# A change to a kernel

A Trainium2 kernel in Tile. Each change is traced through the code before it is run; then its result is given, and at the end why.

## The inputs

From the reference program:

~~~python
kernel_name = 'mk_seq_preln_d1_jaxref_r4_9ed6d1'
_drawn_inputs = setup_inputs
def setup_inputs(seed: int=0):
    np.random.seed(seed)
    _w = jnp.asarray
    def _L0_attn_setup():
        import jax, jax.numpy as jnp
        import numpy as np
        DIM = 256
        HEADS = 16
        DIM_HEAD = 64
        DIM_INNER = HEADS * DIM_HEAD
        def rms_norm(x, gamma):
            eps = 1e-12
            norm = jnp.maximum(jnp.linalg.norm(x, axis=-1, keepdims=True), eps)
            return x / norm * x.shape[-1] ** 0.5 * (gamma + 1.0)
        key = jax.random.key(seed)
        k1, k2, k3 = jax.random.split(key, 3)
        x = jax.random.normal(k1, (2, 512, DIM), dtype=jnp.float32)
        gamma = jnp.zeros((DIM,), dtype=jnp.float32)
        w_qkv = jax.random.normal(k2, (DIM, DIM_INNER * 3), dtype=jnp.float32) * DIM ** (-0.5)
        w_out = jax.random.normal(k3, (DIM_INNER, DIM), dtype=jnp.float32) * DIM_INNER ** (-0.5)
        return {'x': x, 'gamma': gamma, 'w_qkv': w_qkv, 'w_out': w_out}
    _L0_attn_in = _L0_attn_setup()
    def _L0_ffn_setup():
        import jax, jax.numpy as jnp
        import numpy as np
        NUM_EXPERTS = 8
        TOP_K = 2
        key = jax.random.key(seed)
        ks = jax.random.split(key, 4)
        B, S, H, F = (4, 1024, 256, 1024)
        x = jax.random.normal(ks[0], (B, S, H), dtype=jnp.float32)
        router_w = jax.random.normal(ks[1], (H, NUM_EXPERTS), dtype=jnp.float32) * 0.02
        w1 = jax.random.normal(ks[2], (H, F), dtype=jnp.float32) * 0.02
        b1 = jnp.zeros((F,), dtype=jnp.float32)
        w2 = jax.random.normal(ks[3], (F, H), dtype=jnp.float32) * 0.02
        b2 = jnp.zeros((H,), dtype=jnp.float32)
        return {'x': x, 'router_w': router_w, 'w1': w1, 'b1': b1, 'w2': w2, 'b2': b2}
    _L0_ffn_in = _L0_ffn_setup()
    _d = {'L0_attn_x': _L0_attn_in['x'], 'L0_attn_gamma': _L0_attn_in['gamma'], 'L0_attn_w_qkv': _L0_attn_in['w_qkv'], 'L0_attn_w_out': _L0_attn_in['w_out'], 'L0_ffn_router_w': _L0_ffn_in['router_w'], 'L0_ffn_w1': _L0_ffn_in['w1'], 'L0_ffn_b1': _L0_ffn_in['b1'], 'L0_ffn_w2': _L0_ffn_in['w2'], 'L0_ffn_b2': _L0_ffn_in['b2']}
    _x0 = _d['L0_attn_x']
    _d['L0_attn_x'] = jax.random.normal(jax.random.fold_in(jax.random.key(seed), 1), (8, 512, 256), dtype=_x0.dtype)
    del _x0
    return _d
def setup_inputs(seed=0):
    import zlib
    import numpy as np
    out = dict(_drawn_inputs(seed))
    spreads = {'L0_attn_gamma': (0.0, 0.416), 'L0_ffn_b1': (0.0, 0.1), 'L0_ffn_b2': (0.0, 0.1)}
    factors = {'L0_ffn_router_w': 8.0}
    for name, (base, spread) in spreads.items():
        noise = np.random.default_rng([zlib.crc32(name.encode()), seed]).standard_normal(out[name].shape)
        drawn = base * np.exp(spread * noise) if base else spread * noise
        out[name] = jnp.asarray(drawn.astype(out[name].dtype))
    for name, factor in factors.items():
        out[name] = (out[name] * factor).astype(out[name].dtype)
    return out
~~~

## The kernel

This version passes the check below. Parts that the changes do not touch are left out, as marked.

~~~python
from contextlib import ExitStack
from math import log
import concourse.bass as bass
import concourse.tile as tile
from concourse import mybir
from concourse.bass import ts
from concourse.masks import make_identity
from concourse._compat import with_exitstack
F32 = mybir.dt.float32
F32R = mybir.dt.float32r
F16 = mybir.dt.float16
BF16 = mybir.dt.bfloat16
U32 = mybir.dt.uint32
AF = mybir.ActivationFunctionType
ALU = mybir.AluOpType
AX = mybir.AxisListType
PSUM = bass.MemoryType.PSUM
DRAM = bass.MemoryType.DRAM
HEADS = 16
DH = 64
LN_EPS = 1e-5
NORM_EPS = 1e-12
P = 128
LAG = 6
# ... lines 25 to 34 stand in the diff
XB = 4
class Ordered:
    def __init__(self, tc, engine, on=False):
        self.tc, self.engine, self.on, self.last = tc, engine, on, None
    def __getattr__(self, name):
        method = getattr(self.engine, name)
        def issue(*args, **kw):
            i = method(*args, **kw)
            if self.on:
                if self.last is not None:
                    self.tc.add_manual_dep(
                        i.ins, self.last.name,
# ... lines 47 to 77 left out
):
    nc = Core(tc)
    nc.keep_order(True)
    B, S, D = x.shape
    INNER = HEADS * DH
    NE = router_w.shape[1]
    NF = w1.shape[1] // P
    NT = S // P
    NC = D // P
    NP = HEADS // 2
    NTA = B * NT
    const = ctx.enter_context(tc.tile_pool(name="const", bufs=1))
    stage = ctx.enter_context(tc.tile_pool(name="stage", bufs=SB))
    e_p = ctx.enter_context(tc.tile_pool(name="e", bufs=4))
    hl_p = ctx.enter_context(tc.tile_pool(name="hl", bufs=HLB))
    o_p = ctx.enter_context(tc.tile_pool(name="o", bufs=2))
    work = ctx.enter_context(tc.tile_pool(name="work", bufs=1))
    vt_p = ctx.enter_context(tc.tile_pool(name="vt", bufs=1))
    small = ctx.enter_context(tc.tile_pool(name="small", bufs=1))
    stat = ctx.enter_context(tc.tile_pool(name="stat", bufs=1))
    tiny = ctx.enter_context(tc.tile_pool(name="tiny", bufs=3))
# ... lines 99 to 103 left out
    def load_x(b, queues=(nc.sync,)):
        xs[b] = const.tile([P, NT, D], F32, tag="x", name=f"x{b}", bufs=XB)
        for i, q in enumerate(queues):
            rows = ts(i, NT // len(queues))
            q.dma_start(out=xs[b][:, rows, :], in_=xr[b][:, rows, :])
    def load_x_piece(b, t):
        if t == 0:
            xs[b] = const.tile([P, NT, D], F32, tag="x", name=f"x{b}", bufs=XB)
        nc.sync.dma_start(out=xs[b][:, t, :], in_=xr[b][:, t, :])
    def staged(name, src, eng, shape=(NC, 512)):
        t = stage.tile([P, *shape], F32, tag="stage", name=name)
        eng.dma_start(out=t, in_=src)
        return t
    wqkv_r = w_qkv.rearrange("(c p) f -> p c f", p=P)
    load_x(0, (nc.sync, nc.scalar))
    gam = small.tile([P, NC], F32, name="gam")
    nc.sync.dma_start(out=gam, in_=gamma.rearrange("(c p) -> p c", p=P))
# ... lines 121 to 130 stand in the diff
    def load_small():
        nc.sync.dma_start(out=w_r, in_=router_w.rearrange("(c p) e -> p c e", p=P))
        nc.sync.dma_start(out=b_1, in_=b1.rearrange("(c p) -> p c", p=P))
        nc.sync.dma_start(out=b_2, in_=b2.partition_broadcast(P))
    ident = const.tile([P, P], F32, name="ident")
    make_identity(tc.nc, ident)
    halves = small.tile([P, 2, NT], F32, name="halves")
    nc.vector.memset(halves[:, 0, :], -0.5)
    nc.vector.memset(halves[:, 1, :], 0.5)
    ones = const.tile([P, P], F32, name="ones")
    nc.vector.memset(ones, 1.0)
    gam1 = small.tile([P, NC], F32, name="gam1")
    first = small.tile([P, 1], F32, name="first")
    nc.scalar.activation(first, ones[:, 0:1], AF.Exp)
    wqk = [const.tile([P, NC, 2, INNER], F16, name=f"wqk{i}") for i in range(2)]
    wr = small.tile([P, NC, 2 * NE], F16, name="wr")
    w1s = const.tile([P, 2, NC, NF * P], F16, name="w1s")
    w2s = const.tile([P, 2, NF, D], F16, name="w2s")
    def split(hi, lo, src, f, eng=nc.scalar):
        if eng is nc.scalar:
            eng.activation(hi, src, AF.Copy, scale=f)
        else:
            eng.tensor_scalar(hi, src, f, None, ALU.mult)
# ... lines 154 to 167 stand in the diff
            accum_out=sums[name][:, col[0], col[1] : col[1] + 1],
        )
    def new_sums(name, k, m):
        sums[name] = stat.tile([P, k, m], F32, name=f"sums_{name}")
    def total(name):
        _, k, m = sums[name].shape
        pn = bank("pn")
        nc.tensor.matmul(
            pn[:, 0 : k * m], ones, sums[name].rearrange("p k m -> p (k m)"), start=True, stop=True
        )
        return pn[:, 0 : k * m].rearrange("p (k m) -> p k m", m=m), [
            pn[:, 128 * i : 128 * i + k] for i in range(1, 4)
        ]
    def added(pn):
        nc.vector.tensor_reduce(pn[1][0], pn[0], AX.X, ALU.add)
        return pn[1][0]
    def powers(name, pn):
        v, (n, u, s) = nc.vector, pn[1]
        u, s = u.bitcast(U32), s.bitcast(U32)
        v.tensor_scalar(n, n, 1e-30, 1e36, ALU.max, ALU.min)
        v.tensor_scalar(u, n.bitcast(U32), 23, None, ALU.logical_shift_right)
        v.tensor_scalar(u, u, 3, None, ALU.add)
        v.tensor_scalar(u, u, 1, None, ALU.logical_shift_right)
        v.tensor_scalar(s, u, -1, 202, ALU.mult, ALU.add)
        out = stat.tile([P, n.shape[1]], U32, name=f"s_{name}")
        v.tensor_scalar(out, s, 23, None, ALU.logical_shift_left)
        return out.bitcast(F32), u, s
    def inverses(name, u, s):
        v = nc.vector
        v.tensor_scalar(s, u, 52, None, ALU.add)
        si = stat.tile(list(u.shape), U32, name=f"si_{name}")
        v.tensor_scalar(si, s, 23, None, ALU.logical_shift_left)
        return si.bitcast(F32)
# ... lines 201 to 211 stand in the diff
        s, u, z = powers(f"qk{half}", n2)
        powers_of["qk", half] = s
        def rest():
            ab = stat.tile([P, 2], U32, name=f"ab_{half}")
            w = stat.tile([P, 1], U32, name=f"w_{half}")
            v.tensor_copy(w, u[:, 1:2])
            v.tensor_tensor(z[:, 0:1], u[:, 0:1], w, ALU.add)
            v.tensor_scalar(z[:, 0:1], z[:, 0:1], 101, 254, ALU.add, ALU.min)
            v.tensor_scalar(w, z[:, 0:1], 1, None, ALU.logical_shift_right)
            v.tensor_tensor(u[:, 0:1], z[:, 0:1], w, ALU.subtract)
            v.tensor_scalar(ab[:, 0:1], u[:, 0:1], 23, None, ALU.logical_shift_left)
# ... lines 223 to 239 stand in the diff
        m = added(n2)
        b2 = stat.tile([P, 1], F32, name="b2_w")
        v.tensor_scalar(m, m, 1e34, None, ALU.min)
        v.tensor_scalar(b2, m[:, 1:2], 2.0, None, ALU.mult)
        v.scalar_tensor_tensor(m[:, 1:2], m[:, 0:1], 512.0, b2, ALU.mult, ALU.add)
        s, u, z = powers("w", n2)
        si = inverses("w", u, z)
        f = stat.tile([P, 1], F32, name="f_w")
        v.tensor_tensor(f, si[:, 1:2], si[:, 2:3], ALU.mult)
        factors["w1"], factors["1/w1"] = s[:, 0:1], si[:, 0:1]
        factors["h"], factors["w2"], factors["1/hw2"] = s[:, 1:2], s[:, 2:3], f
    x2d = [dram.tile([P, NT, D], F32, tag=f"x2_{b}", name=f"x2_{b}") for b in range(B - XB)]
    comb = stat.tile([P, B, NT], F32, name="comb")
    with ExitStack() as att:
        ps_s = att.enter_context(tc.tile_pool(name="ps_s", bufs=2, space=PSUM))
        ps_o = att.enter_context(tc.tile_pool(name="ps_o", bufs=1, space=PSUM))
        ps_m = att.enter_context(tc.tile_pool(name="ps_m", bufs=3, space=PSUM))
        QK = [
            [work.tile([P, 2, S], F16, tag=f"{n}{r}", name=f"{n}{r}") for n in ("QT", "KT")]
            for r in range(RING)
        ]
        VT = [vt_p.tile([P, HEADS, VW], F16, tag=f"VT{r}", name=f"VT{r}") for r in range(NT)]
        for name, off in (("q1", 512), ("k1", INNER + 512)):
            raw[name] = []
            for c in range(NC):
# ... lines 265 to 275 stand in the diff
        def need(n, *what):
            assert made.get(what, 0) == n, (what, made.get(what))
        def bank(name):
            return ps_m.tile([P, S], F32, tag="pm", name=name)
        def part_qk(n, half, c, cols=slice(0, 512), eng=nc.scalar):
            i = "qk".index(n)
            hi, lo = (w[:, c, i, ts(half, 512)][:, cols] for w in wqk)
            src = raw[f"{n}{half}"][c][:, cols]
            for p in range(cols.start // P, cols.stop // P):
                done("wqk", NP // 2 * half + p)
            return split(hi, lo, src, factors["qk", half][:, i, c : c + 1], eng)
        def squares(name, i, key, chunks=range(NC)):
            for c in chunks:
                square(name, (i, c), raw[key][c], gam1[:, c : c + 1])
        def find(fn, *args):
            pn = total(args[-1])
            return None, lambda: fn(*args[:-1], pn)
        def find_rest(fn, *args):
            pn = total(args[-1])
            return None, lambda: fn(*args[:-1], pn)()
        def split_qk1(n, c, eng):
            if ("qk", 1) not in factors:
# ... lines 298 to 307 stand in the diff
        def load_wo(j):
            wo_r = w_out.rearrange("(c p) d -> p c d", p=P)
            raw_o[j] = staged(f"w_o{j}", wo_r[:, ts(j, 4), :], nc.sync, (4, D))
        def square_wo(j, i):
            square("o", (j, i), raw_o[j][:, 2 * i : 2 * i + 2, :].rearrange("p c d -> p (c d)"))
        def square_wo_v(j, i):
            square_v("o", (j, i), raw_o[j][:, 2 * i : 2 * i + 2, :].rearrange("p c d -> p (c d)"))
        def square_wr():
            nc.vector.memset(sums["o"][:, 2, 1:2], 0.0)
            square("o", (2, 0), w_r.rearrange("p c e -> p (c e)"))
        def split_wo(k, eng):
            j, c = divmod(k, 2)
            pairs = slice(2 * k, 2 * k + 2)
            split(
                wo[0][:, pairs, :], wo[1][:, pairs, :], raw_o[j][:, 2 * c : 2 * c + 2, :],
                factors["o"][:, j : j + 1], eng,
            )()
            done("wo", j)
        def split_wr():
            split(wr[:, :, 0:NE], wr[:, :, NE : 2 * NE], w_r, factors["o"][:, 2:3])()
            done("wr")
        norm1, norm2 = {}, {}
        def sums1(b, t):
            if b not in norm1:
                norm1[b] = [tiny.tile([P, NT, 2], F32, tag="mv", name="mv")]
            stats = tiny.tile([P, 6], F32, tag="stats", name="stats")
            nc.vector.bn_stats(stats, xs[b][:, t, :])
            nc.vector.bn_aggr(norm1[b][0][:, t, :], stats)
        def scale1(b):
            g = nc.vector if b == 0 else nc.gpsimd
            mv = norm1[b][0]
            both_p = tiny.tile([P, 2, NT], F32, tag="norm", name="norm")
            g.tensor_scalar(both_p[:, 0, :], mv[:, :, 1], LN_EPS, None, ALU.add)
            g.tensor_scalar(both_p[:, 1, :], mv[:, :, 1], float(D), 1e-30, ALU.mult, ALU.max)
            nc.gpsimd.tensor_tensor(both_p, both_p, halves, ALU.pow)
            nm = tiny.tile([P, NT], F32, tag="nm1", name="nm1")
            g.tensor_scalar(nm, mv[:, :, 0], -1.0, None, ALU.mult)
            rstd, norm = both_p[:, 0, :], both_p[:, 1, :]
            g.tensor_tensor(norm, norm, rstd, ALU.mult)
            g.tensor_scalar(norm, norm, NORM_EPS, float(D) ** -0.5, ALU.max, ALU.mult)
            norm1[b] = [nm, None, norm, rstd]
        def scale1_rest(b):
            norm, rstd = norm1[b][2:]
            nc.vector.reciprocal(norm, norm)
        def scale1_last(b):
            norm, rstd = norm1[b][2:]
            (nc.vector if b == 0 else nc.gpsimd).tensor_tensor(norm, norm, rstd, ALU.mult)
        xn = {}
        def normalize(norm, b, t, tag):
            if t == 0:
                pool, what = (stage, "stage") if (tag, b) != ("x", 0) else (e_p, "e")
                xn[tag, b] = pool.tile([P, NT, D], F32, tag=what, name=f"{tag}{b}")
            nm, _, sc = norm[b][:3]
            done("xn", tag, b)
# ... lines 362 to 364 left out
            eng.tensor_scalar(
                xn[tag, b][:, t, :], src[:, t, :], nm[:, c], sc[:, c], ALU.add, ALU.mult
            )
        def transpose_rows(b, c):
            if c == 0:
                t = work.tile([P, NC, 2, S], F16, tag="xnT", bufs=2, name=f"xnT{b}")
                xnT[b] = t.rearrange("p c i (t q) -> p c i t q", q=P)
            pt = bank("pt") if b else first_s[:, c, :]
            need(NT, "xn", "x", b)
# ... lines 374 to 376 left out
            return (
                lambda: nc.scalar.copy(hi, pt),
                lambda: (nc.vector.tensor_tensor(lo, pt, hi, ALU.subtract), done("xnT", b)),
            )
        parts_of, yT = {}, {}
        def split_rows(tag, b, k):
            n = xn[tag, b].rearrange("p t d -> p (t d)")
            if k == 0:
                hl = stage.tile([P, 2, NT * D], F16, tag="stage", name=f"{tag}hl{b}")
# ... lines 386 to 388 left out
            if k < 2:
                assert made["xn", tag, b] >= (k + 1) * NT // 2
# ... lines 391 to 393 left out
            if k == 3:
                t = work.tile([P, 2, NT, NC, P], F16, tag="xnT", bufs=2, name=f"{tag}T{b}")
# ... lines 396 to 398 left out
                    transpose=True,
                )
                if tag == "y":
                    yT[b] = t
                    done("yT", b)
                else:
                    xnT[b] = t.rearrange("p i t c q -> p c i t q")
                    done("xnT", b)
                    done("xnT", b)
        PARTS = ((0, 0), (1, 0), (0, 1))
        def make_v(b, t, j):
# ... lines 410 to 416 stand in the diff
                    nc.tensor.matmul(
                        pm, xnT[b][:, c, i, t], wv[m][:, c, ts(j, 512)],
# ... lines 419 to 429 stand in the diff
                    nc.vector.tensor_tensor(
                        vt[:, :, DH + 2 : VW], src, vt[:, :, 0:DH], ALU.subtract
                    ),
                    done("v", b, j),
                ),
            )
        def project_qk(pair, n):
            b, p = divmod(pair, NP)
            need(NC, "xnT", b)
            need(2 * NC, "wqk", p)
            pm = bank("pqk")
            for k in range(3 * NC):
                c, (i, m) = k % NC, PARTS[k // NC]
                nc.tensor.matmul(
# ... lines 444 to 454 stand in the diff
            def low():
                f = factors["out", p // (NP // 2)][:, n : n + 1]
                nc.vector.scalar_tensor_tensor(lo, pm, f, hi, ALU.mult, ALU.subtract)
# ... lines 458 to 466 stand in the diff
                    r = ts(h, DH)
                    nc.tensor.matmul(
                        ps[:, h, :], q[r, i, ts(t, P)], k[r, m, :], start=(j == 0), stop=(j == 2)
                    )
            mx = tiny.tile([P, 2], F32, tag="mx", name="mx", bufs=4)
            e = e_p.tile([P, 2, S], F32, tag="e", name="e")
            hl = hl_p.tile([P, 2, 2, S], F16, tag="hl", name="hl")
            hT[n] = hl_p.tile([P, 2, 2, NT, P], F16, tag="hT", name="hT", bufs=HTB)
            def top():
                nc.vector.tensor_reduce(mx, ps, AX.X, ALU.max, negate=True)
            def exp():
# ... lines 478 to 484 stand in the diff
                    nc.scalar.copy(hl[:, 0], e)
            def low():
                for h in range(2):
                    nc.gpsimd.tensor_tensor(hl[:, 1, h], e[:, h, :], hl[:, 0, h], ALU.subtract)
                nc.sync.dma_start(
                    out=hT[n].rearrange("p i h c q -> p (i h c) q"),
                    in_=hl.rearrange("p i h s -> p (i h s)"),
                    transpose=True,
# ... lines 493 to 508 stand in the diff
                            dst[:, h, 0:m], a[:, i, h, c, :], w,
                            start=(t % 2 == 0 and h == 0 and c == 0 and i == 0 and m == DH + 1),
                            stop=(t % 2 == 1 and h == 1 and c == NT - 1 and i == 1),
# ... lines 512 to 518 stand in the diff
                O[pair] = o_p.tile([P, NT, 2, DH], F32, tag="O", name=f"O{pair}")
            nc.vector.tensor_tensor(
                O[pair][:, t : t + 2], po.pop(k)[:, :, :, 0:DH],
                rden.to_broadcast([P, 2, 2, DH]), ALU.mult,
            )
            done("O", pair)
        def transpose_o(pair):
            need(2, "O", pair)
            pt = bank("pot")
            o = O.pop(pair).rearrange("p t h d -> p t (h d)")
            for t in range(NT):
                nc.tensor.transpose(pt[:, ts(t, P)], o[:, t, :], ident)
            OT[pair] = work.tile([P, 2, S], F16, tag="OT", name=f"OT{pair}", bufs=8)
# ... lines 532 to 538 stand in the diff
                    nc.vector.tensor_tensor(lo, pt, hi, ALU.subtract),
                    done("o", pair // 4),
                ),
            )
        def project(b, half, t):
            pm = bank("pp")
            need(NP // 2, "o", 2 * b + half)
            need(2, "wo", half)
            k = 0
            for i, m in PARTS:
                for p in range(half * NP // 2, (half + 1) * NP // 2):
                    o = OT[b * NP + p]
                    nc.tensor.matmul(
                        pm[:, :D], o[:, i, ts(t, P)], wo[m][:, p, :],
                        start=(k == 0), stop=(k == 3 * NP // 2 - 1),
                    )
                    k += 1
            xt, f = xs[b][:, t, :], factors["1/ov"][:, half : half + 1]
            if half == 0:
                return None, lambda: nc.vector.scalar_tensor_tensor(
                    xt, pm[:, :D], f, xt, ALU.mult, ALU.add
                )
            def add():
                nc.vector.scalar_tensor_tensor(xt, pm[:, :D], f, xt, ALU.mult, ALU.add)
                if b < B - XB:
# ... lines 564 to 566 left out
            return None, add
# ... lines 568 to 573 left out
        def scale2(b):
            g, mv = nc.gpsimd, norm2[b][0]
            t = tiny.tile([P, 2, NT], F32, tag="pow2", name="pow2")
            g.tensor_scalar(t[:, 0, :], mv[:, :, 1], LN_EPS, None, ALU.add)
            g.tensor_scalar(t[:, 1, :], mv[:, :, 0], -1.0, None, ALU.mult)
            g.tensor_tensor(t[:, 0, :], t[:, 0, :], halves[:, 0, :], ALU.pow)
            norm2[b] = [t[:, 1, :], None, t[:, 0, :]]
        def router_logits(b):
            pl = bank("pl")
            need(1, "yT", b)
            need(1, "wr")
            for t in range(NT):
                dst = pl[:, ts(t, 2 * NE)]
                for c in range(NC):
                    nc.tensor.matmul(
                        dst, yT[b][:, 0, t, c, :], wr[:, c, :],
                        start=(t == 0 and c == 0), stop=False, skip_group_check=True,
                    )
                    nc.tensor.matmul(
                        dst[:, 0:NE], yT[b][:, 1, t, c, :], wr[:, c, 0:NE],
                        start=False, stop=(t == NT - 1 and c == NC - 1), skip_group_check=True,
# ... lines 595 to 597 left out
            src, f = pl[:, 0 : NT * 2 * NE], factors["1/r"]
            return lambda: nc.scalar.activation(lg, src, AF.Copy, scale=f), None
        lgs = {}
        def route(b):
# ... lines 602 to 609 left out
            return [
                lambda: g.tensor_tensor(
                    prob, lgs[b][:, :, 0:NE], lgs[b][:, :, NE : 2 * NE], ALU.add
# ... lines 613 to 616 left out
                lambda: v.tensor_reduce(one, prob, AX.X, ALU.add),
                lambda: v.reciprocal(one, one),
                lambda: g.tensor_tensor(prob, prob, ones8, ALU.mult),
                lambda: [best_of(t) for t in range(NT)],
                lambda: v.tensor_reduce(one, tops, AX.X, ALU.add),
                lambda: v.reciprocal(one, one),
                lambda: g.tensor_tensor(tops, tops, one.to_broadcast([P, NT, 2]), ALU.mult),
                lambda: v.tensor_reduce(comb[:, b, :], tops, AX.X, ALU.add),
# ... lines 625 to 634 left out
        cold = hl_p.tile([P, 256], F16, tag="hT", name="cold", bufs=HTB)
        nc.gpsimd.memset(cold, 0.0)
        warm = ps_s.tile([P, 2, S], F32, tag="ps", name="warm")
        first_s = ps_s.tile([P, 2, S], F32, tag="ps", name="first_s")
        def warm_up(n):
            for i in range(n):
                nc.tensor.matmul(warm[:, 0, 0:256], cold[:, 0:P], cold, start=True, stop=True)
        warm_up(WARM[0])
        for r in range(NT):
            nc.gpsimd.memset(VT[r][:, :, DH : DH + 2], 1.0)
        for t in range(NT):
            sums1(0, t)
# ... lines 647 to 653 stand in the diff
        nc.vector.tensor_tensor(gam2, gam1, gam1, ALU.mult)
        scale1_rest(0)
        scale1_last(0)
        for t in range(NT):
            normalize(norm1, 0, t, "x")
# ... lines 659 to 665 stand in the diff
            high()
        cols = slice(0, P)
        for _, low in parts:
            low()
        wq, wk = [[part_qk(n, 0, c, cols) for c in range(NC)] for n in "qk"]
        cols = slice(P, 2 * P)
        next_lows = [part_qk(n, 0, c, cols) for n in "qk" for c in range(NC)]
        for low in wq:
            low()
        rest()
        for low in wk:
            low()
        pairs = [project_qk(0, n) for n in range(2)]
        warm_up(WARM[2])
# ... lines 680 to 694 stand in the diff
        NS = B * NP * NT
        units = {}
        def at(step, pos, fn, *args):
            step += pos == "d"
            units.setdefault((step, pos), []).append((fn, args))
        def square_w(n, j, i):
            t = raw_w[n, j].rearrange("p c d -> p (c d)")
            square_v("w", ((0, 2)[n - 1], 2 * j + i), t[:, ts(i, 512)])
        def square_b1():
            nc.vector.memset(sums["w"][:, 1, 1:4], 0.0)
            square("w", (1, 0), b_1)
        raw_w = {}
        def load_w(n, j, k):
            if k == 0:
                raw_w[n, j] = stage.tile(
                    [P, NC, 512] if n == 1 else [P, 4, D], F32, tag="stage", name=f"w_{n}{j}"
# ... lines 711 to 717 left out
                src = w2.rearrange("(c p) d -> p c d", p=P)[:, ts(j, 4), :]
                nc.sync.dma_start(out=t[:, k, :], in_=src[:, k, :])
        def split_w(n, j, i):
            t = raw_w[n, j]
            if n == 1:
                cols = ts(j, 512)
                low = split(w1s[:, 0, i, cols], w1s[:, 1, i, cols], t[:, i, :], factors["w1"])
            else:
                r, q = slice(4 * j + 2 * i, 4 * j + 2 * i + 2), slice(2 * i, 2 * i + 2)
                low = split(w2s[:, 0, r, :], w2s[:, 1, r, :], t[:, q, :], factors["w2"])
            lows.append(low)
        at(-1, "d", start_v)
# ... lines 730 to 759 stand in the diff
                    at(5 + 8 * n + 4 * j + k, "d", load_w, n, j, k)
                    at(23 + 16 * n + 8 * j + k, "d", load_w, n, j, k)
# ... lines 762 to 798 stand in the diff
            for fn, args in units.pop((step, pos), []):
                parts = fn(*args)
                if parts and pos in "ab":
                    later.append(parts)
            return later
        def finish(later):
            for parts in later:
                for part in parts:
                    if part is not None:
                        part()
        order = [*range(B - XB, B), *range(B - XB)]
        x2, hs, res, wide = {}, {}, {}, {}
        def load_x2(b):
            x2[b] = hl_p.tile([P, NT, D], F32, tag="hT", name=f"x2s_{b}", bufs=HTB)
            nc.sync.dma_start(out=x2[b], in_=x2d[b])
        def make_y(b):
            return [
                *[(sums2, b, t) for t in range(NT)], (scale2, b),
                *[(normalize, norm2, b, t, "y") for t in range(NT)],
                *[(split_rows, "y", b, k) for k in range(4)],
            ]
        def expand(j, f, ahead=False):
            b = order[j]
            if j % 2:
                if f % 2 == 0:
                    wide[b, f // 2] = vt_p.tile(
                        [P, 2, 2, S], F16, tag=f"VT{f // 2}", name=f"h{b}_{f}"
# ... lines 826 to 834 left out
            for i, m in PARTS:
                for c in range(NC):
                    nc.tensor.matmul(
                        ph, w1s[:, m, c, ts(f, P)], yT[b][:, i, :, c, :],
                        start=(k == 0), stop=(k == 3 * NC - 1),
# ... lines 840 to 843 left out
            def gelu():
                nc.scalar.activation(
                    h, ph, AF.Gelu_apprx_tanh, bias=b_1[:, f : f + 1], scale=factors["1/w1"]
                )
                if j:
                    nc.scalar.activation(hi, h, AF.Copy, scale=factors["h"])
            def low():
                if j == 0:
                    nc.vector.tensor_scalar(hi, h, factors["h"], None, ALU.mult)
                nc.vector.scalar_tensor_tensor(lo, h, factors["h"], hi, ALU.mult, ALU.subtract)
            return gelu, low
        shares = {}
        def add_bias(b, t):
            g, c = nc.gpsimd, comb[:, b, t : t + 1]
            if t == 0:
                f = tiny.tile([P, NT], F32, tag="shares", name="shares")
                g.tensor_scalar(f, comb[:, b, :], factors["1/hw2"], None, ALU.mult)
# ... lines 861 to 863 left out
            g.tensor_scalar(bias, b_2, c, None, ALU.mult)
            g.tensor_tensor(x2[b][:, t, :], x2[b][:, t, :], bias, ALU.add)
        def contract(j, t):
            b = order[j]
            if t == 0:
                res[b] = hl_p.tile([P, NT, D], F32, tag="hl", name=f"res{b}")
# ... lines 870 to 879 left out
            nc.vector.scalar_tensor_tensor(
                r, pf[:, :D], shares.pop((b, t)), x2[b][:, t, :], ALU.mult, ALU.add
# ... lines 882 to 885 left out
        for k, item in enumerate(make_y(r0)):
# ... lines 887 to 890 left out
        for k, item in enumerate(make_y(r1)):
            at(ND - 12 + k if k < 9 else ND - 9 + (9, 9, 10, 10)[k - 9], "d", *item)
        held = []
# ... lines 894 to 901 left out
        def take_highs(groups):
            for high, low in groups:
# ... lines 904 to 907 left out
        for d in range(ND + LAG // 2 + 1):
# ... lines 909 to 913 left out
            groups = run(d, "a")
# ... lines 915 to 917 left out
            take_highs(groups)
# ... lines 919 to 923 left out
            w = 2 * d - LAG
# ... lines 925 to 931 left out
        assert not units, units
# ... lines 933 to 935 left out
        for t in range(NT):
            put(1, t, both, project, B - 1, 1, t)
        for j in range(1, B):
            b = order[j]
            if j + 1 < B:
                for k, item in enumerate(make_y(order[j + 1])):
# ... lines 942 to 945 left out
            if j + 3 < B and order[j + 3] < B - XB:
# ... lines 947 to 952 left out
        for t in range(NT):
            put(B - 1, 11, add_bias, order[B - 1], t)
        nc.scalar.activation(first, ones[:, 0:1], AF.Gelu_apprx_tanh)
        later = expand(0, EARLY)
        both(transpose_o, B * NP - 1)
# ... lines 958 to 962 left out
        for j in range(B + 1):
            for k in range(NT):
                for f in (2 * k, 2 * k + 1) if j < B else ():
# ... lines 966 to 969 left out
        assert not beside, beside
# ... lines 971 to 975 left out
def kernel(**inputs):
# ... lines 977 to 983 left out
    for name in _INS:
        a = _np.ascontiguousarray(inputs[name])
        arrays[f"in_{name}_dram"] = a
        args.append(
            nc.dram_tensor(
                f"in_{name}_dram", a.shape, _mybir.dt.from_np(a.dtype), kind="ExternalInput"
            ).ap()
        )
    for i, (shape, dtype) in enumerate(_OUTS):
        dt = _mybir.dt.from_np(_np.dtype(dtype))
        args.append(nc.dram_tensor(f"out_{i}_dram", shape, dt, kind="ExternalOutput").ap())
# ... lines 995 to 999 left out
~~~

## The check

Each version is built for the chip and then run in the instruction-level simulator with its race detector on. The run must end, and the outputs must be finite and agree with the reference within bounds. A version can fail by a data race, a semaphore race, a deadlock, NaN or inf, wrong values, a read of memory that it has not written, or a refusal by the build. The simulator fills memory that was never written with NaN and refuses most reads of bytes that still belong to an earlier tile. Tile gives a tile its slot at its first write; tiles of one tag take their slots in the order in which the code first writes them, while other ready work may be reordered; a deadlock over slots is found when the kernel is built.

## Change 1, to the kernel above

~~~diff
--- before.py
+++ after.py
@@ -25,10 +25,8 @@
 RING = 2
 VW = 130
 WARM = 54, 12, 8
-VECTOR_QK, VECTOR_V, VECTOR_O = (5, 8, 11, 12, 13, 16, 17, 18, 19), (0, 1, 6), ()
-CAST_BOTH = (21,)
 EARLY = 7
-XD = 5
+XD = 3
 HLB, HTB = 5, 7
 SB = 4
 FILL = 96
@@ -121,10 +119,12 @@
     raw = {}
     for name, off, eng in (
         ("q0", 0, nc.scalar), ("k0", INNER, nc.sync), ("v0", 2 * INNER, nc.sync),
-        ("v1", 2 * INNER + 512, nc.sync),
     ):
         t = staged(f"w_{name}", wqkv_r[:, :, off : off + 512], eng)
         raw[name] = [t[:, c, :] for c in range(NC)]
+    load_x(1)
+    t = staged("w_v1", wqkv_r[:, :, 2 * INNER + 512 : 3 * INNER], nc.sync)
+    raw["v1"] = [t[:, c, :] for c in range(NC)]
     w_r = small.tile([P, NC, NE], F32, name="w_r")
     b_1 = small.tile([P, NF], F32, name="b_1")
     b_2 = const.tile([P, D], F32, name="b_2")
@@ -154,14 +154,14 @@
         return lambda: nc.vector.scalar_tensor_tensor(lo, src, f, hi, ALU.mult, ALU.subtract)
     sums = {}
     def square(name, col, src, scale=1.0):
-        pool, what = (hl_p, "hT") if name in ("qk0", "v", "qk1") else (stage, "stage")
+        pool, what = (hl_p, "hT") if name in ("qk0", "v0", "v1", "qk1") else (stage, "stage")
         junk = pool.tile([P, 1024], BF16, tag=what, name="junk", bufs=HTB if what == "hT" else SB)
         nc.scalar.activation(
             junk[:, 0 : src.shape[-1]], src, AF.Square, scale=scale,
             accum_out=sums[name][:, col[0], col[1] : col[1] + 1],
         )
     def square_v(name, col, src, scale=1.0):
-        pool, what, n = (hl_p, "hT", HTB) if name in ("v", "qk1") else (stage, "stage", SB)
+        pool, what, n = (hl_p, "hT", HTB) if name in ("v0", "v1", "qk1") else (stage, "stage", SB)
         junk = pool.tile([P, 512], BF16, tag=what, name="junk", bufs=n)
         nc.vector.scalar_tensor_tensor(
             junk, src, scale, src, ALU.mult, ALU.mult,
@@ -201,11 +201,13 @@
     factors = {}
     powers_of = {}
     def with_gamma(*key):
-        f = stat.tile([P, 2, NC], F32, name="f_" + "".join(map(str, key)))
-        s = powers_of[key if len(key) > 1 else key[0]]
-        factors[key if len(key) > 1 else key[0]] = f
-        for i in range(2):
-            nc.scalar.activation(f[:, i, :], gam1, AF.Copy, scale=s[:, i : i + 1])
+        name = key if len(key) > 1 else key[0]
+        powers2 = powers_of[name]
+        k = powers2.shape[1]
+        f = stat.tile([P, k, NC], F32, name="f_" + "".join(map(str, key)))
+        factors[name] = f
+        for i in range(k):
+            nc.scalar.activation(f[:, i, :], gam1, AF.Copy, scale=powers2[:, i : i + 1])
     def find_qk(half, n2):
         v = nc.vector
         added(n2)
@@ -223,17 +225,19 @@
             v.tensor_scalar(ab[:, 1:2], w, 23, None, ALU.logical_shift_left)
             factors["out", half] = ab.bitcast(F32)
         return rest
-    def find_v(n2):
+    inverse_v = stat.tile([P, 2], U32, name="si_v")
+    def find_v(j, n2):
         added(n2)
-        s, u, z = powers("v", n2)
-        powers_of["v"] = s
-        factors["1/v"] = inverses("v", u, z)
+        s, u, z = powers(f"v{j}", n2)
+        powers_of[f"v{j}"] = s
+        nc.vector.tensor_scalar(z, u, 52, None, ALU.add)
+        nc.vector.tensor_scalar(inverse_v[:, j : j + 1], z, 23, None, ALU.logical_shift_left)
     def find_o(n2):
         added(n2)
         factors["o"], u, z = powers("o", n2)
         si = inverses("o", u, z)
         f = stat.tile([P, 2], F32, name="f_o")
-        nc.vector.tensor_tensor(f, si[:, 0:2], factors["1/v"], ALU.mult)
+        nc.vector.tensor_tensor(f, si[:, 0:2], inverse_v.bitcast(F32), ALU.mult)
         factors["1/ov"], factors["1/r"] = f, si[:, 2:3]
     def find_w(n2):
         v = nc.vector
@@ -265,11 +269,15 @@
                 t = work.tile([P, 512], F32, tag="OT", name=f"w_{name}", bufs=8)
                 nc.sync.dma_start(out=t, in_=wqkv_r[:, c, off : off + 512])
                 raw[name].append(t)
-        for b in range(1, XB):
+        for b in range(2, XB):
             load_x(b)
         wv = [work.tile([P, NC, INNER], F16, name=f"wv{i}") for i in range(2)]
         wo = [work.tile([P, NP, D], F16, name=f"wo{i}") for i in range(2)]
         xnT, O, OT, po, hT = {}, {}, {}, {}, {}
+        groups = [(0, 0), (1, 0), (0, 1), (1, 1)] + [(b, j) for b in range(2, B) for j in range(2)]
+        turn = {g: u for u, g in enumerate(groups)}
+        seq = [b * NP + j * NP // 2 + p for b, j in groups for p in range(NP // 2)]
+        place = {pair: i for i, pair in enumerate(seq)}
         made = {}
         def done(*what):
             made[what] = made.get(what, 0) + 1
@@ -298,10 +306,10 @@
                 with_gamma("qk", 1)
             part_qk(n, 1, c, eng=eng)()
         def split_wv(c, j, eng):
-            if "v" not in factors:
-                with_gamma("v")
+            if f"v{j}" not in factors:
+                with_gamma(f"v{j}")
             cols = ts(j, 512)
-            f = factors["v"][:, j, c : c + 1]
+            f = factors[f"v{j}"][:, 0, c : c + 1]
             split(wv[0][:, c, cols], wv[1][:, c, cols], raw[f"v{j}"][c], f, eng)()
             done("wv", j)
         raw_o = {}
@@ -410,7 +418,8 @@
             pm = bank("pv")
             need(NC, "xnT", b)
             need(NC, "wv", j)
-            assert b == 0 or made.get(("pv", b - 1), 0) >= 16 * (j + 1)
+            u = turn[b, j]
+            assert u < 2 or made.get(("pv", u - 2), 0) >= 16
             k = 0
             for i, m in PARTS:
                 for c in range(NC):
@@ -419,11 +428,11 @@
                         start=(k == 0), stop=(k == 3 * NC - 1),
                     )
                     k += 1
-            vt = VT[t][:, 8 * j : 8 * j + 8, :]
+            vt = VT[t][:, 8 * (u % 2) : 8 * (u % 2) + 8, :]
             src = pm.rearrange("p (h e) -> p h e", e=DH)
             return (
                 lambda: (
-                    nc.vector.tensor_copy if b == 0 and 4 * j + t in VECTOR_V
+                    nc.vector.tensor_copy if u < 2 and (0, 0, 0, 0, 0, 0, 0, 0)[4 * u + t]
                     else nc.scalar.copy
                 )(vt[:, :, 0:DH], src),
                 lambda: (
@@ -444,11 +453,11 @@
                     pm, wqk[m][:, c, n, ts(p, P)], xnT[b][:, c, i],
                     start=(k == 0), stop=(k == 3 * NC - 1),
                 )
-            dst = QK[pair % RING][n]
+            dst = QK[place[pair] % RING][n]
             hi, lo = dst[:, 0, :], dst[:, 1, :]
             def high():
                 f = factors["out", p // (NP // 2)][:, n : n + 1]
-                if 2 * pair + n in VECTOR_QK:
+                if place[pair] < 10 and (0, 0, 0, 0, 0, 0, 0, 0, 0, 0, 0, 0, 0, 0, 0, 0, 0, 0, 0, 0)[2 * place[pair] + n]:
                     nc.vector.tensor_scalar(hi, pm, f, None, ALU.mult)
                 else:
                     nc.scalar.activation(hi, pm, AF.Copy, scale=f)
@@ -458,9 +467,9 @@
                 done("qk", pair)
             return high, low
         def scores(n):
-            pair, t = divmod(n, NT)
-            need(2, "qk", pair)
-            q, k = QK[pair % RING]
+            i, t = divmod(n, NT)
+            need(2, "qk", seq[i])
+            q, k = QK[i % RING]
             ps = ps_s.tile([P, 2, S], F32, tag="ps", name="ps")
             for j, (i, m) in enumerate(PARTS):
                 for h in range(2):
@@ -478,7 +487,7 @@
                 for h in range(2):
                     nc.scalar.activation(e[:, h, :], ps[:, h, :], AF.Exp, bias=mx[:, h : h + 1])
             def high():
-                if n in CAST_BOTH:
+                if n < 34 and (0, 0, 0, 0, 0, 0, 0, 0, 0, 0, 0, 0, 0, 0, 0, 0, 0, 0, 0, 0, 0, 0, 0, 0, 0, 0, 0, 0, 0, 0, 0, 0, 0, 0)[n]:
                     nc.scalar.copy(hl[:, 0, 0], e[:, 0, :])
                     nc.vector.tensor_copy(hl[:, 0, 1], e[:, 1, :])
                 else:
@@ -493,16 +502,17 @@
                 )
             return top, exp, high, low
         def weigh(n):
-            pair, t = divmod(n, NT)
-            b, p = divmod(pair, NP)
+            i, t = divmod(n, NT)
+            b, p = divmod(seq[i], NP)
+            u = turn[b, p // 4]
             need(NT, "v", b, p // 4)
-            done("pv", b)
+            done("pv", u)
             if t % 2 == 0:
                 po[n // 2] = ps_o.tile([P, 2, 2, DH + 1], F32, tag="po", name="po")
             dst, a = po[n // 2][:, t % 2], hT.pop(n)
             for h in range(2):
                 for c in range(NT):
-                    v = VT[c][:, 2 * p + h, :]
+                    v = VT[c][:, 8 * (u % 2) + 2 * (p % 4) + h, :]
                     for i, w, m in ((0, v[:, 0 : DH + 1], DH + 1), (0, v[:, DH + 2 : VW], DH),
                                     (1, v[:, 0 : DH + 1], DH + 1)):
                         nc.tensor.matmul(
@@ -512,7 +522,7 @@
                             skip_group_check=True,
                         )
         def divide(k):
-            pair, t = k // 2, k % 2 * 2
+            pair, t = seq[k // 2], k % 2 * 2
             rden = tiny.tile([P, 2, 2, 1], F32, tag="rden", name="rden")
             nc.vector.reciprocal(rden, po[k][:, :, :, DH : DH + 1])
             if t == 0:
@@ -532,7 +542,7 @@
             hi, lo = OT[pair][:, 0, :], OT[pair][:, 1, :]
             return (
                 lambda: (
-                    nc.vector.tensor_copy if pair in VECTOR_O
+                    nc.vector.tensor_copy if place[pair] < 8 and (0, 0, 0, 0, 0, 0, 0, 0)[place[pair]]
                     else nc.scalar.copy
                 )(hi, pt),
                 lambda: (
@@ -647,7 +657,7 @@
         nc.vector.tensor_scalar_add(gam1, gam, 1.0)
         gam2 = stat.tile([P, NC], F32, name="gam2")
         scale1(0)
-        for name, k, m in (("qk0", 2, NC), ("v", 2, NC), ("qk1", 2, NC), ("o", 3, 2), ("w", 3, 4)):
+        for name, k, m in (("qk0", 2, NC), ("v0", 1, NC), ("v1", 1, NC), ("qk1", 2, NC), ("o", 3, 2), ("w", 3, 4)):
             new_sums(name, k, m)
         for i in range(2):
             squares("qk0", i, "qk"[i] + "0")
@@ -659,7 +669,7 @@
         rest = find_qk(0, total("qk0"))
         with_gamma("qk", 0)
         for c in range(NC):
-            square_v("v", (0, c), raw["v0"][c], gam2[:, c : c + 1])
+            square_v("v0", (0, c), raw["v0"][c], gam2[:, c : c + 1])
         parts = [transpose_rows(0, c) for c in range(NC)]
         warm_up(WARM[1])
         for high, _ in parts:
@@ -680,15 +690,13 @@
         for high, low in pairs:
             high()
             low()
-        squares("v", 1, "v1")
-        squares("qk1", 0, "q1", [0])
         for low in next_lows:
             low()
         cols = slice(2 * P, 4 * P)
         last_lows = [part_qk(n, 0, c, cols) for n in "qk" for c in range(NC)]
         lows = []
         def start_v():
-            find_v(total("v"))
+            find_v(0, total("v0"))
         def take_last():
             for low in last_lows:
                 low()
@@ -730,30 +738,34 @@
         at(-1, "d", take_last)
         at(0, "e", split_wv, 0, 0, nc.scalar)
         at(0, "e", split_wv, 1, 0, nc.scalar)
-        at(3, "d", split_wv, 0, 1, nc.scalar)
-        at(2, "d", split_wv, 1, 1, nc.scalar)
-        at(5, "e", split_qk1, "q", 0, nc.vector)
-        at(4, "z", split_qk1, "q", 1, nc.scalar)
-        at(5, "e", split_qk1, "k", 0, nc.vector)
-        at(5, "e", split_qk1, "k", 1, nc.vector)
-        at(-1, "d", squares, "qk1", 0, "q1", [1])
-        at(1, "d", squares, "qk1", 1, "k1", [0])
-        at(2, "b", squares, "qk1", 1, "k1", [1])
-        at(3, "b", find_rest, find_qk, 1, "qk1")
+        at(3, "d", squares, "v1", 0, "v1", [0])
+        at(3, "d", squares, "v1", 0, "v1", [1])
+        at(5, "b", find, find_v, 1, "v1")
+        at(6, "e", split_wv, 0, 1, nc.scalar)
+        at(7, "e", split_wv, 1, 1, nc.scalar)
+        at(4, "d", squares, "qk1", 0, "q1", [0])
+        at(5, "d", squares, "qk1", 0, "q1", [1])
+        at(6, "d", squares, "qk1", 1, "k1", [0])
+        at(7, "d", squares, "qk1", 1, "k1", [1])
+        at(8, "b", find_rest, find_qk, 1, "qk1")
+        at(9, "e", split_qk1, "q", 0, nc.scalar)
+        at(10, "e", split_qk1, "q", 1, nc.scalar)
+        at(11, "e", split_qk1, "k", 0, nc.scalar)
+        at(12, "e", split_qk1, "k", 1, nc.scalar)
         at(2, "d", load_small)
         at(3, "d", load_wo, 0)
-        at(5, "z", square_wo, 0, 0)
-        at(8, "d", square_wo, 0, 1)
-        at(3, "d", load_wo, 1)
-        at(6, "d", square_wo, 1, 0)
-        at(6, "d", square_wo_v, 1, 1)
-        at(4, "d", square_wr)
+        at(6, "d", square_wo, 0, 0)
+        at(6, "d", square_wo, 0, 1)
+        at(4, "d", load_wo, 1)
+        at(9, "d", square_wo, 1, 0)
+        at(9, "d", square_wo, 1, 1)
+        at(9, "d", square_wr)
         at(10, "b", find, find_o, "o")
-        at(12, "e", split_wr)
-        at(11, "d", split_wo, 0, nc.scalar)
+        at(13, "d", split_wr)
+        at(11, "e", split_wo, 0, nc.scalar)
         at(12, "e", split_wo, 1, nc.scalar)
-        at(12, "d", split_wo, 2, nc.vector)
-        at(17, "d", split_wo, 3, nc.scalar)
+        at(18, "e", split_wo, 2, nc.scalar)
+        at(20, "e", split_wo, 3, nc.scalar)
         for n in (1, 2):
             for j in range(2):
                 for k in range(4):
@@ -762,37 +774,40 @@
                 for i in range(2):
                     at(11 + 8 * n + 4 * j + 2 * i, "e", square_w, n, j, i)
                 for i in range(2):
-                    at((46, 50, 54, 58, 62, 66, 70, 74)[4 * (n - 1) + 2 * j + i], "z", split_w, n, j, i)
-        at(35, "d", square_b1)
+                    at(30 + 16 * n + 8 * j + 4 * i, "z", split_w, n, j, i)
+        at(35, "e", square_b1)
         at(44, "b", find, find_w, "w")
-        for b in range(B):
+        for i, pair in enumerate(seq):
+            for n in range(2):
+                at(2 * i - 2, "a", project_qk, pair, n)
+            if i + 1 < len(seq):
+                at((5, 7, 9, 11, 13, 15, 17, 19)[i] if i < 8 else 2 * i + 5, "b", transpose_o, pair)
+        for u, (b, j) in enumerate(groups):
+            for t in range(NT):
+                if (b, j) != (B - 1, 1):
+                    at(((13, 15, 17, 19))[t] if u == 0 else 8 * u + 13 + 2 * t, "a", project, b, j, t)
+                if u < 2:
+                    at(((1, 1, 1, 2), (4, 5, 7, 9))[u][t], "a", make_v, b, t, j)
+                else:
+                    at(8 * u - 5 + 2 * t, "a", make_v, b, t, j)
+        for b in range(1, B):
             s0 = 16 * b
-            for p in range(NP):
-                at(s0 + 2 * p - 2, "a", project_qk, b * NP + p, 0)
-                at(s0 + 2 * p - 2, "a", project_qk, b * NP + p, 1)
-                if (b, p) != (B - 1, NP - 1):
-                    at((s0 + 2 * p + 1 + LAG // 2 + 1) if b else (5, 7, 11, 11, 14, 15, 17, 19)[p], "b", transpose_o, b * NP + p)
             for t in range(NT):
-                at(s0 + (13 + 2 * t if b else (13, 15, 17, 19)[t]), "a", project, b, 0, t)
-                at(s0 + 3 + 2 * t if b else (5, 8, 4, 10)[t], "a", make_v, b, t, 1)
-                at((s0 - 5 + 2 * t if b > 1 else (11, 13, 13, 17)[t]) if b else (1, 1, 1, 2)[t], "a", make_v, b, t, 0)
-            if b + 1 < B:
-                at(s0 - 5 if b else 5, "d", scale1_rest, b + 1)
-                at(s0 - 4 if b else 5, "d", scale1_last, b + 1)
+                at(s0 - 25 + t // 2 + 3 * (b == 4) if b > 1 else (-1, -1, -1, -1)[t], "d", sums1, b, t)
+            at(s0 - 22 + 3 * (b == 4) if b > 1 else -1, "d", scale1, b)
+            at(s0 - 21 + 3 * (b == 4) if b > 1 else 0, "d", scale1_rest, b)
+            at(s0 - 20 + 3 * (b == 4) if b > 1 else 0, "d", scale1_last, b)
+            for t in range(NT):
+                at(s0 - 15 + t if b > 1 else (1, 1, 1, 1)[t], "d", normalize, norm1, b, t, "x")
+            if b < B - XB + 1:
                 for t in range(NT):
-                    at(s0 + 21 + 2 * t, "a", project, b, 1, t)
-                    at(s0 - 9 + t // 2 if b else (1, 1, 2, 1)[t], "d", sums1, b + 1, t)
-                    at(s0 + (1 + t if b else (5, 5, 6, 6)[t]), "d", normalize, norm1, b + 1, t, "x")
-                at(s0 - 6 if b else 3, "d", scale1, b + 1)
-                if b + XB < B:
-                    for t in range(NT):
-                        at(s0 + 30 + 2 * t, "d", load_x_piece, b + XB, t)
-                if b + 1 < XD:
-                    for c in range(NC):
-                        at(s0 + (6 + 2 * c if b else (8, 9)[c]), "b", transpose_rows, b + 1, c)
-                else:
-                    for k in range(4):
-                        at(s0 + (4, 6, 6, 7)[k], "zd"[k // 2], split_rows, "x", b + 1, k)
+                    at(s0 + 14 + 2 * t if b > 1 else 37 + t, "d", load_x_piece, b + XB - 1, t)
+            if b < XD:
+                for c in range(NC):
+                    at(s0 - 10 + 2 * c if b > 1 else (2, 3)[c], "b", transpose_rows, b, c)
+            else:
+                for k in range(4):
+                    at(s0 + (-12, -10, -10, -9)[k], "zd"[k // 2], split_rows, "x", b, k)
         del units[-2, "a"]
         def run(step, pos):
             later = []
~~~

### Trace

1. The diff, in order.
- Constants: `XD` becomes 3; `VECTOR_*` and `CAST_BOTH` go.
- Loads: x1 is loaded before `w_v1` (tags "x", "stage").
- Squares: "v" becomes "v0" and "v1", with junk in tag "hT".
- Factors: `with_gamma` takes its width from the powers, and `inverse_v` [P,2] replaces `factors["1/v"]`.
- Orders: `groups`, `turn`, `seq` and `place` reorder pairs; `make_v`, `weigh`, `scores`, `divide` and the QK ring are indexed by them.
- Selectors: tuples of zeros send high casts to Scalar.
- Schedule: many `at(...)` move, among them some of the weight splits, sums, normalize, transposes and x loads (tags "stage", "x", "xnT", "pm").

2. Position order inside a step. `step += pos == "d"` stores a "d" unit one step later. The passing code has `at(3, "d", split_wv, 0, 1, ...)`, stored at (4,d), and `make_v(0, 2, 1)` at (4,a), whose `need(NC, "wv", j)` is a count assert. So "d" runs before "a". `start_v` at (0,d) feeds `split_wv` at (0,e), so "d" also runs before "e". That "b" follows "d" is likely, though the line that runs "b" is left out.

3. Are the v factors written before they are read? `square_v("v0", ...)` fills both columns of `sums["v0"]`, and `find_v(0, total("v0"))` writes `inverse_v[:, 0:1]`. Squares of v1 are at (4,d), `find_v` at (5,b), and `split_wv` of half 1 at (6,e) and (7,e). `find_o` at (10,b) reads both columns. `f[:, 0, c:c+1]` fits the new [P,1,NC] tile. This closes.

4. Pair order. `seq` begins 0–3, 8–11, 4–7, 12–15. Pair 8 projects at (6,a); x1 is normalized at (2,d) and transposed at (2,b) and (3,b). Pair 4 projects at (14,a), after `split_qk1` at 9 to 12. `scores(n)` reads `QK[i % RING]` and the writer uses `place[pair] % RING`, so the two agree.

5. V ring. Can u=2 overwrite half 0 while u=0 is still read? `w = 2 * d - LAG` makes step d weigh n = 2d−6 and 2d−5, so n=15 is issued at step 10. `make_v` of u=2 starts at 11 with `made.get(("pv", u - 2), 0) >= 16` met. It ends at 17, and n=32 is weighed at 19. u=1 is made at 4, 5, 7 and 9, and n=16 is weighed at 11. The last group, u=15, has its writes at 115 to 121 and its first weigh, n=240, at 123. All fit.

6. Tag "x" with four slots. x4 is loaded at 38 to 41, after `project(0,1,t)` at 21 to 27; its sums are at 43 and 44. x5 is loaded at 47 to 53, after `project(1,1,t)` at 37 to 43; its sums start at 56. x7 is loaded at 79 to 85, with sums from 88. No read precedes its load.

7. Tag "stage", `SB = 4`, early trips. q0, k0, v0 and v1 fill it. xn1 takes a slot at (2,d), after `take_last` at (0,d) has freed q0. `w_o0` comes at (4,d) and `w_o1` at (5,d), in the slots of k0 and v0. The junk of `square_wo 0` at (7,d) meets w_v1, w_o0 and w_o1 live, with v1 read until (7,e). Is there a fourth slot? xn1 was last read by the transposes at 3, so its slot is in the free pool and the junk takes it. This one closes with no slot to spare.

8. Same tag, steps 12 to 18. `w_o0` is released by `split_wo` 0 and 1 at (11,e) and (12,e). `w_o1` is read by k=2 and k=3, since `j, c = divmod(k, 2)` gives j=1: `at(18, "e", split_wo, 2, ...)` and `at(20, "e", split_wo, 3, ...)`. Before the change these ran at (13,d) and (18,d). So `w_o1` now stays live until 20e.

9. New tiles in that window. `at(5 + 8 * n + 4 * j + k, "d", load_w, ...)` with n=1 makes w_10 at (14,d) and w_11 at (18,d). `normalize` of b=2 runs at `s0 - 15 + t` = 17+t, stored at 18 to 21; t=0 takes a "stage" tile, read until `transpose_rows` at (22,b) and (24,b). After 18d the four live tiles are w_o1, w_10, w_11 and xn2.

10. Next first write of the tag: `square_w(1,0,0)` at 11+8 = (19,e). It calls `square_v("w", ...)`; "w" is not in `("v0", "v1", "qk1")`, so the junk is tag "stage", a fifth tile. Which of the four can free first? w_10 is read by this very instruction and again at 21e. w_11 is read at 23e and 25e. xn2 waits for the transposes at 22 and 24. w_o1 waits for `split_wo(3)` at 20e.

11. Can `split_wo(3)` run ahead of the junk? Its high is a Scalar activation, but `split` returns its low as `nc.vector.scalar_tensor_tensor(lo, src, f, hi, ...)`, which reads `raw_o[1]` on Vector. `square_v` is also on Vector and is written first. `nc.keep_order(True)` turns on `Ordered`, which adds a manual dependency from each instruction to the engine's previous one. So the low at 20e waits for the square at 19e, which waits for a slot, which waits for that low. The body of `Core`, which says which engines are kept in order, is left out; the wrapper itself is written per engine. The Trainium skill also describes VectorE's queue as strict FIFO.

12. Does another path break the cycle? xn2's transposes at 22 and 24 need normalize t=3 at (21,d) and stand on TensorE behind `scores` of step 21, whose `ps` slots wait for `top` of step 20 on Vector, after the square. In the old schedule w_o1 was released at (18,d), ahead of 19e, so the junk had exactly one slot; the old count therefore agrees with the constant 4.

13. Remaining places, briefly. `find_o` at (10,b) follows squares at (10,d), and the tuple lengths 20, 34 and 8 cover their guards. The new Scalar copies from PSUM and SBUF have legal operands.

14. Weighing: values and asserts hold where printed. The fault met first is the fifth "stage" tile at 19e, a cycle between a slot and Vector's kept order, present on every schedule if Vector is kept in order. The forecast is a deadlock found at build; what remains is that the unseen wrapper may leave Vector free to reorder.

Verdict before the run: it deadlocks (chance of passing: 11 in 100).

### Result

The version deadlocked.

~~~text
DeadlockException: Deadlock detected!
Tile junk_2525 (needed by I-2526, InstTensorScalarPtr from kernel.py::40) is waiting for a slot of tag 'stage' of pool 'stage' (bufs=4); all of that tag's slots are held by w_10_1930, w_11_2387, w_o1_851, x2_2389.
Tile pqk_2625 (needed by I-2626, InstMatmult from kernel.py::40) is waiting for a slot of tag 'pm' of pool 'ps_m' (bufs=3); all of that tag's slots are held by pot_2591, pp_2501, pv_2514.
If the tiles on a line above must be live at the same time, raise bufs= for their tag or give some of them another tag.
  line 1010, in kernel: with _tile.TileContext(nc, schedule_with_timeline_sim=True) as tc:
~~~

## Trying a fix

Steps 9 to 12 found it: `junk_2525` is the (19,e) square, blocked by `w_10_1930`, `w_11_2387`, `x2_2389` and `w_o1_851`, whose release at (20,e) stands behind it on Vector. The `pm` line, with `pqk_2625` waiting, is likely the consequence, since banks await Vector reads.

~~~diff
--- before.py
+++ after.py
@@ -765,6 +765,6 @@
         at(11, "e", split_wo, 0, nc.scalar)
         at(12, "e", split_wo, 1, nc.scalar)
-        at(18, "e", split_wo, 2, nc.scalar)
-        at(20, "e", split_wo, 3, nc.scalar)
+        at(16, "e", split_wo, 2, nc.scalar)
+        at(17, "e", split_wo, 3, nc.scalar)
         for n in (1, 2):
             for j in range(2):
~~~

With `w_o1` released at (17,e), step 18 holds `w_10`, `w_11` and `xn2`, leaving the fourth slot for the junk at (19,e). `find_o` at (10,b) still precedes both splits. Later, `xn3` with `hl3`, then `xn4` with `hl4`, meet at most two weight tiles, within four slots. The new orders have asserts that tracing already passed; what remains is a second slot cycle or a race that the first fault hid. Chance of passing: 80 in 100.

The patched version passed the check.

The run confirms that the build now orders the work and that races and values pass, with no second slot cycle; the patched version was not run on a chip. The patch cures the fault for the check by moving the last two readers of `w_o1` before step 18, and gives up only the change's later places for those two splits. Neither moved line was tested alone. That the `pm` line was a consequence remains an inference, though the line is gone.

## Why change 1 failed

The deciding rule is the slot count of tag "stage" (`SB = 4`) taken together with Vector's order: a first write cannot wait for a slot whose release stands behind it on the same ordered engine. The count comes from the printed constant and the message, the order from `keep_order` and `Ordered`. Before the change `at(17, "d", split_wo, 3, ...)`, stored at (18,d), released `w_o1` ahead of the square at (19,e).

On a chip. The build stops while the instructions are being ordered, so no program exists and nothing reaches a chip.

The trace in hindsight. Steps 8 to 11 decided it: the four holders and the Vector junk that they name are those of the message. In step 6, "after `project(0,1,t)` at 21 to 27" has the wrong places: `turn[0, 1]` is 2, so 8*2+13+2t gives 29, 31, 33, 35. The conclusion stands, since x4 is loaded at 38 to 41.

Step 11 rested on the left-out body of `Core`, and step 14 left open whether Vector might reorder; the deadlock settles that doubt for this schedule. Step 2 inferred from a left-out loop that "b" follows "d". The trace did not foresee the `pqk` line. It named no second fault, and the patched version showed none.

To carry over. When a schedule change delays the last reader of a tile in a tag with few slots, or moves a first write of that tag, list the live tiles at each first write that this affects. The build deadlocks there if every holder's release must wait for the waiting instruction, either because it is written behind it on the same ordered engine or through a chain of dependencies over other engines, as with `xn2`, whose last readers are transposes on TensorE.
